# A change to a kernel

A Trainium2 kernel in Tile. Each change is traced through the code before it is run; then its result is given, and at the end why.

## The inputs

From the reference program:

~~~python
kernel_name = 'mk_seq_preln_d1_jaxref_r4_b75da5'
~~~

The reference program's inputs, by name, type and shape:

~~~text
L0_attn_x: float32 [4, 2048, 256]
L0_attn_Wq: float32 [256, 256]
L0_attn_bq: float32 [256]
L0_attn_Wk: float32 [256, 256]
L0_attn_bk: float32 [256]
L0_attn_Wv: float32 [256, 256]
L0_attn_bv: float32 [256]
L0_attn_Wo: float32 [256, 256]
L0_attn_bo: float32 [256]
L0_attn_prior_lambda: float32 []
L0_ffn_wqkv: float32 [2, 256, 1536]
L0_ffn_q_scale: float32 [2, 64]
L0_ffn_k_scale: float32 [2, 64]
L0_ffn_wo: float32 [2, 512, 256]
L0_ffn_ln_g: float32 [2, 256]
L0_ffn_ln_b: float32 [2, 256]
L0_ffn_w1: float32 [2, 256, 1364]
L0_ffn_b1: float32 [2, 1364]
L0_ffn_w2: float32 [2, 682, 256]
L0_ffn_b2: float32 [2, 256]
~~~

## The kernel

This version passes the check below. Parts that the changes do not touch are left out, as marked.

~~~python
from contextlib import ExitStack
import numpy as np
import concourse.bass as bass
import concourse.tile as tile
from concourse import mybir
from concourse._compat import with_exitstack
F32 = mybir.dt.float32
F32R = mybir.dt.float32r
BF16 = mybir.dt.bfloat16
AF = mybir.ActivationFunctionType
ALU = mybir.AluOpType
AX = mybir.AxisListType
PSUM = bass.MemoryType.PSUM
DRAM = bass.MemoryType.DRAM
P = 128
D = 256
B, N = 4, 2048
NC = N // P
QT = 512
NQT = N // QT
NH, HD = 16, 16
VS = HD + 1
VW = NH * VS + 16
KS, KM = 6 * HD, 6 * HD + 3
LEAD = 24
LEAST = 100
PROJECT_AT, XT_BUFS = 60, 4
REACH = 60
BAND = P + 2 * (REACH - 1)
DEPTH, LH, LD = 2, 8, 64
INNER = LH * LD
HID = 682
FULL = HID // P
TAIL = HID - FULL * P
TB = 64
NB = 2 * FULL + 1
EPS = 1e-5
SLOTS, ATTEND_AT, GATHER_AT, GLU_AT = 8, 10, 19, 54
MASKED = -1e30
C_MASK, C_ID = 0, 2 * P
C_BAND = 3 * P
C_ALL = C_BAND + BAND
def host_constants():
    i = np.arange(P)
    out = np.zeros((P, C_ALL), np.float32)
    out[:, C_MASK : C_MASK + P] = np.where(i[None, :] < i[:, None], MASKED, 0.0)
    out[:, C_MASK + P : C_MASK + 2 * P] = np.where(i[None, :] > i[:, None], MASKED, 0.0)
    out[:, C_ID : C_ID + P] = np.eye(P)
    d = np.abs(i[:, None] + (REACH - 1) - np.arange(BAND)[None, :]).astype(np.float32)
    prior = np.zeros_like(d)
    for period, weight, sigma in ((1.0, 0.8, 0.5), (30.0, 0.4, 2.0)):
        prior = prior + np.float32(weight) * np.exp(
            -((d - np.float32(period)) ** 2) / np.float32(2.0 * sigma**2)
        )
    out[:, C_BAND:] = prior
    return out
def rotary_tables():
    half = np.arange(0, LD, 2, dtype=np.float32)
    inv_freq = np.float32(1.0) / np.float32(10000.0) ** (half / np.float32(LD))
    t = np.arange(N, dtype=np.float32)
    freqs = t[:, None] * inv_freq[None, :]
    base = (half + np.float32(0.4 * LD)) / np.float32(1.4 * LD)
    power = (t - np.float32(N // 2)) / np.float32(P // 2)
    scale = base[None, :] ** power[:, None]
    cos, sin = np.cos(freqs), np.sin(freqs)
    out = np.stack([cos * scale, sin * scale, cos / scale, sin / scale], 1).astype(np.float32)
    return np.ascontiguousarray(out.reshape(NC, P, 4, LD // 2).transpose(1, 0, 2, 3))
class Timetable:
    def __init__(self):
        self.runs = {}
        self.slot = 0
    def add(self, gen, start, stride=1):
        self.runs.setdefault(start, []).append((gen, stride))
    def run(self, until=None):
        while self.runs and (until is None or self.slot < until):
            for gen, stride in self.runs.pop(self.slot, []):
                try:
                    next(gen)
                except StopIteration:
                    continue
                self.runs.setdefault(self.slot + stride, []).append((gen, stride))
            self.slot += 1
# ... lines 83 to 105 left out
):
    nc = tc.nc
    batches = x.shape[0]
    cp = ctx.enter_context(tc.tile_pool(name="const", bufs=1))
    small = ctx.enter_context(tc.tile_pool(name="small", bufs=4))
    dp = ctx.enter_context(tc.tile_pool(name="dram", bufs=1, space=DRAM))
    cst = cp.tile([P, C_BAND], F32, tag="cst", name="cst")
    nc.sync.dma_start(cst, consts[:, :C_BAND])
    mask = cst[:, C_MASK : C_MASK + 2 * P]
    ident = cst[:, C_ID : C_ID + P]
    nhalf = cp.tile([P, 16], F32, tag="nhalf", name="nhalf")
    nc.gpsimd.memset(nhalf, -0.5)
    def bf16_parts(dst, src, rest):
        nc.vector.tensor_copy(dst[0], src)
        nc.vector.tensor_tensor(rest, src, dst[0], ALU.subtract)
        nc.vector.tensor_copy(dst[1], rest)
        nc.vector.tensor_tensor(dst[2], rest, dst[1], ALU.subtract)
    lw, b1s, b2s, tables = [], [], [], []
    for l in range(DEPTH):
        w = {key: [P, 2, 2 * INNER] for key in "qkv"}
        w["wo"] = [P, 2, 4 * D]
        w["w1"] = [P, 2, 2 * NB * P]
        w["w2"] = [P, 2, (FULL + 1) * D]
        lw.append({key: dp.tile(v, F32, tag=f"{key}{l}", name=f"{key}{l}") for key, v in w.items()})
        b1s.append(cp.tile([P, NB], F32, tag=f"b1{l}", name=f"b1{l}"))
        b2s.append(cp.tile([P, D], F32, tag=f"b2{l}", name=f"b2{l}"))
        tables.append(dp.tile([P, NC, 4, LD], F32, tag=f"td{l}", name=f"td{l}"))
    def prepare_layers(wp, psum):
        def staged(width, name):
            return wp.tile([P, width], F32, tag="s", name=f"s_{name}")
        def store(s, dst, at, name):
            width = s.shape[1]
            h = wp.tile([P, width], F32R, tag="h", name=f"h_{name}")
            low = wp.tile([P, width], F32R, tag="l", name=f"l_{name}")
            tc.keep_in_program_order(nc.scalar.copy(h, s))
            tc.keep_in_program_order(
                nc.gpsimd.tensor_tensor(low, s, h.bitcast(F32), ALU.subtract)
            )
            yield
            nc.sync.dma_start(dst[:, 0, at : at + width], h.bitcast(F32))
            nc.sync.dma_start(dst[:, 1, at : at + width], low.bitcast(F32))
        for l in range(DEPTH):
# ... lines 148 to 151 left out
            lb = wp.tile([P, 2, 2], F32, tag="lb", name=f"lb{l}")
            sc = wp.tile([P, 2, LD], F32, tag="sc", name=f"sc{l}")
# ... lines 154 to 189 left out
            for c in range(0, NC, 2):
                rot = wp.tile([P, 2, 4, half], F32, tag="rot", name=f"rot{l}{c}", bufs=1)
                nc.sync.dma_start(rot, rotary[:, c : c + 2])
                tb = wp.tile([P, 2, 4, LD], F32, tag="tb", name=f"tb{l}{c}", bufs=1)
# ... lines 194 to 230 left out
            for i in range(0, FULL + 1, 2):
# ... lines 232 to 243 left out
                yield
    def inverse_root(dst, var, least, op):
        nc.vector.tensor_scalar(var, var, least, None, op)
        nc.gpsimd.tensor_tensor(dst, var, nhalf[:, : var.shape[1]], ALU.pow)
    def norm_stats(parts, name):
        n = len(parts)
        mv = small.tile([P, n, 2], F32, tag=f"mv{n}", name=f"mv_{name}")
        for i, pieces in enumerate(parts):
            st = small.tile([P, len(pieces), 6], F32, tag=f"st{len(pieces)}", name=f"st_{name}_{i}")
            for j, piece in enumerate(pieces):
                nc.vector.bn_stats(st[:, j, :], piece)
            nc.vector.bn_aggr(mv[:, i, :], st)
        var = small.tile([P, n], F32, tag=f"var{n}", name=f"var_{name}")
        nc.vector.tensor_copy(var, mv[:, :, 1])
        rstd = small.tile([P, n], F32, tag=f"rstd{n}", name=f"rstd_{name}")
        inverse_root(rstd, var, EPS, ALU.add)
        return mv, rstd
    def evacuate(h, l, ps):
        nc.scalar.copy(h, ps)
        nc.vector.tensor_tensor(l, ps, h.bitcast(F32), ALU.subtract)
    def dense(ps, lefts, rights, last=True, first=True):
        n = len(lefts)
        for k in range(n):
            (lh, ll), (rh, rl) = lefts[k], rights[k]
            for i, (a, c) in enumerate(((lh, rh), (lh, rl), (ll, rh))):
                nc.tensor.matmul(
                    ps, a, c, start=first and k == 0 and i == 0,
                    stop=last and k == n - 1 and i == 2,
                )
    def rows(t):
        return t.rearrange("c p d -> (c p) d")
    def group(t, g):
        return rows(t)[4 * g * P : (4 * g + 4) * P, :].rearrange("(c p) d -> p c d", p=P)
    def kept(key):
        return [
            dp.tile([NC, P, D], F32, tag=f"{key}{b}", name=f"{key}{b}") for b in range(batches)
        ]
    x1s, fs = kept("x1"), [kept(f"f{l}") for l in range(DEPTH)]
    def attention():
        with ExitStack() as es:
            xp = es.enter_context(tc.tile_pool(name="ax", bufs=2))
            hp = es.enter_context(tc.tile_pool(name="ah", bufs=1))
            sp = es.enter_context(tc.tile_pool(name="as", bufs=3))
            ep = es.enter_context(tc.tile_pool(name="ae", bufs=10))
            op = es.enter_context(tc.tile_pool(name="ao", bufs=2))
            lp = es.enter_context(tc.tile_pool(name="lw", bufs=2))
            p1 = es.enter_context(tc.tile_pool(name="p1", bufs=2, space=PSUM))
            p2 = es.enter_context(tc.tile_pool(name="p2", bufs=3, space=PSUM))
            pacc = es.enter_context(tc.tile_pool(name="pa", bufs=1, space=PSUM))
            def psum(name):
                return p2.tile([P, 512], F32, tag="ps", name=name)
            def load_x(b, g):
                t = xp.tile([P, 4, D], F32, tag="x", name=f"x{b}_{g}")
                nc.sync.dma_start(t, group(x[b].rearrange("(c p) d -> c p d", p=P), g))
                return t
            ident_b = hp.tile([P, P], BF16, tag="idb", name="ident_b")
            nc.vector.tensor_copy(ident_b, ident)
            lam_sb = hp.tile([P, 1], F32, tag="lam", name="lam_sb")
            nc.sync.dma_start(lam_sb, lam.partition_broadcast(P))
            bqk_sb = hp.tile([P, 2, 2], F32, tag="bqk", name="bqk_sb")
            nc.sync.dma_start(bqk_sb, bqk)
            nc.vector.tensor_scalar(bqk_sb[:, 0, :], bqk_sb[:, 0, :], 0.25, None, ALU.mult)
            bv_sb = hp.tile([P, D], F32, tag="bv", name="bv_sb")
            nc.sync.dma_start(bv_sb, bv.partition_broadcast(P))
            bo_sb = hp.tile([P, D], F32, tag="bo", name="bo_sb")
            nc.sync.dma_start(bo_sb, bo.partition_broadcast(P))
            band = hp.tile([P, BAND], F32, tag="band", name="band")
            nc.sync.dma_start(band, consts[:, C_BAND:])
            nc.vector.tensor_scalar(band, band, lam_sb, None, ALU.mult)
            band_b = hp.tile([P, 3, BAND], BF16, tag="bandb", name="band_b")
            rest = op.tile([P, QT], F32, tag="rest", name="rest_band")
            bf16_parts([band_b[:, i] for i in range(3)], band, rest[:, :BAND])
            w = hp.tile([P, 2, 4, 2, D], F32R, tag="w", name="aw")
            for i in range(4):
                s = op.tile([P, 2, D], F32, tag="o", name=f"ws{i}")
# ... lines 319 to 325 left out
            for i in range(2):
                v = hp.tile([P, NC, VW], F32, tag=f"v{i}", name=f"v{i}")
                by_head = v[:, :, : NH * VS].rearrange("p c (h d) -> p c h d", d=VS)
                nc.gpsimd.memset(by_head[:, :, :, HD : HD + 1], 1.0)
                nc.gpsimd.memset(v[:, :, NH * VS :], 0.0)
                vs.append((v, by_head))
            for i in range(3):
                t = hp.tile([P, N], BF16, tag=f"ks{i}", name=f"ks{i}")
                nc.gpsimd.memset(t[KS:KM, :], 1.0)
                kst.append(t)
            scratch = [
                [
                    [dp.tile([3, P, N], BF16, tag=f"sc{i}{m}{b}", name=f"sc{i}{m}_{b}") for m in range(2)]
# ... lines 339 to 343 left out
            def normed(b, g):
                xt = load_x(b, g)
                yield
                mv, rstd = norm_stats([[xt[:, i]] for i in range(4)], f"a{b}_{g}")
                neg = small.tile([P, 4], F32, tag="nmean", name=f"nmean_{b}_{g}")
                nc.vector.tensor_scalar(neg, mv[:, :, 0], -1.0, None, ALU.mult)
                for i in range(4):
                    nc.gpsimd.tensor_scalar(
                        xt[:, i], xt[:, i], neg[:, i : i + 1], rstd[:, i : i + 1], ALU.add, ALU.mult
                    )
                yield
                t = xts[b, g] = [
                    xp.tile([P, 2, QT], F32R, tag=f"xT{i}", name=f"xT{i}_{b}_{g}", bufs=XT_BUFS)
                    for i in range(2)
                ]
                for k in range(2):
                    ps = psum(f"xt_{b}_{g}_{k}")
                    for i in range(4):
                        nc.tensor.transpose(
                            ps[:, i * P : (i + 1) * P], xt[:, i, k * P : (k + 1) * P], ident
                        )
                    evacuate(t[0][:, k], t[1][:, k], ps)
                    yield
            def project_qk(b, i, m, g):
                name = f"{b}_{i}_{m}_{g}"
                ps = psum(f"pqk_{name}")
                xT = xts[b, g]
                feats = slice(m * P, (m + 1) * P)
                dense(
                    ps,
# ... lines 374 to 377 left out
                part = op.tile([P, 3, QT], BF16, tag="part", name=f"part_{name}", bufs=3)
                rest = op.tile([P, QT], F32, tag="rest", name=f"rest_{name}")
# ... lines 380 to 388 left out
                )
            def project_v(b, g, pair):
                c = 4 * g + 2 * pair
                xT = xts[b, g]
# ... lines 393 to 407 left out
            def projections(b, parts):
                for g in range(4):
                    if 0 in parts:
                        yield from normed(b, g)
                        for i in range(2):
                            yield from project_qk(b, i, 0, g)
                    if 1 in parts:
                        for i in range(2):
                            yield from project_qk(b, i, 1, g)
                        for pair in range(2):
                            yield from project_v(b, g, pair)
            qst = {}
            def load_head(h):
                b, own = divmod(h, NH)
                m, r = own // 8, slice((own % 8) * HD, (own % 8 + 1) * HD)
                q = qst[h] = sp.tile([P, N], BF16, tag="qs", name=f"qs_{h}")
                k = kst[h % 3]
                at = 0
                for n in (3, 2, 1):
# ... lines 427 to 434 left out
                    at += n * HD
            def in_band(first, at):
                off = at * P - (REACH - 1)
                lo, hi = max(first, off), min(first + QT, off + BAND)
                return lo - first, hi - first, lo - off, hi - off
            tops, negs = {}, {}
            def find_max(u, half):
                h, qc = divmod(u, NC)
                if half == 0 and qc == 0:
                    tops[h] = small.tile([P, NC, 2], F32, tag="tops", name=f"tops_{h}")
                q, k = qst[h], kst[h % 3]
                ps = p1.tile([P, 2, QT], F32, tag="s1", name=f"s1_{u}_{half}")
# ... lines 447 to 460 left out
            def negate(h):
                neg = small.tile([P, NC], F32, tag="neg", name=f"neg_{h}")
                nc.vector.tensor_reduce(neg, tops.pop(h), AX.X, ALU.max, negate=True)
                part = negs[h] = small.tile([P, 3, NC], BF16, tag="negp", name=f"negp_{h}")
                rest = small.tile([P, NC], F32, tag="negr", name=f"negr_{h}")
                bf16_parts([part[:, i] for i in range(3)], neg, rest)
            def place_max(h):
                part = negs.pop(h)
                pt = p2.tile([P, 2 * QT], BF16, tag="ps", name=f"mt_{h}")
                nc.tensor.transpose(pt[: 3 * NC, :P], part.rearrange("p a c -> p (a c)"), ident_b)
                row = small.tile([3 * NC, P], BF16, tag="row", name=f"row_{h}")
                nc.vector.tensor_copy(row, pt[: 3 * NC, :P])
                nc.sync.dma_start(
                    qst[h][KS:KM, :], row
                )
            es_, sums, accs, outs = {}, {}, {}, {}
            def by_dve(s, j):
                lo, hi = in_band(j * QT, s % NC)[:2]
                return hi - lo >= LEAST
# ... lines 480 to 495 left out
            def weights(s, j):
                e = es_[s, j] = ep.tile([P, QT], F32, tag="e", name=f"e_{s}_{j}")
                nc.scalar.activation(e, sums.pop((s, j)), AF.Exp)
            def weigh(s):
                h, kc = divmod(s, NC)
                b, own = divmod(h, NH)
                if kc == 0:
                    accs[h] = pacc.tile([P, QT], F32, tag="acc", name=f"acc_{h}")
                acc = accs[h]
                for j in range(NQT):
                    nc.tensor.matmul(
                        acc[32 * j : 32 * j + 32, :], vs[b % 2][0][:, kc, own * VS : own * VS + 32],
                        es_.pop((s, j)), start=kc == 0, stop=kc == NC - 1,
                    )
                if kc == NC - 1:
                    del qst[h]
                    o = outs[h] = op.tile([P, QT], F32, tag="o", name=f"o_{h}")
                    nc.scalar.copy(o, accs.pop(h))
            o_all = {}
            def normalize(h):
                b, own = divmod(h, NH)
                if own == 0:
                    o_all[b] = hp.tile([P, NC, D], F32, tag="oall", name=f"oall{b}")
# ... lines 519 to 525 left out
                inv = small.tile([P, NC, 1], F32, tag="inv", name=f"inv_{h}")
# ... lines 527 to 534 left out
            def residual(b):
                for g in range(4):
                    x1 = load_x(b, g)
                    oT = [
                        xp.tile([P, 2, QT], F32R, tag=f"xT{i}", name=f"oT{i}_{b}_{g}", bufs=XT_BUFS)
# ... lines 540 to 570 left out
                    neg = small.tile([P, 4], F32, tag="nmean", name=f"nmeanf_{b}_{g}")
                    nc.vector.tensor_scalar(neg, mv[:, :, 0], -1.0, None, ALU.mult)
                    f = xp.tile([P, 4, D], F32, tag="f", name=f"f_{b}_{g}", bufs=1)
# ... lines 574 to 624 left out
    def local_layers():
        with ExitStack() as es:
            fp = es.enter_context(tc.tile_pool(name="f", bufs=1))
            wp = es.enter_context(tc.tile_pool(name="fw", bufs=2))
            pp = es.enter_context(tc.tile_pool(name="fp", bufs=5, space=PSUM))
            pacc = es.enter_context(tc.tile_pool(name="fa", bufs=1, space=PSUM))
            def psum(name):
                return pp.tile([P, 512], F32, tag="ps", name=name)
            qzs = []
            for i in range(2):
                qz = fp.tile([P, 2, 4, P], F32, tag=f"qz{i}", name=f"lqz{i}")
                nc.gpsimd.memset(qz, 0.0)
                qzs.append(qz)
            ws = {}
            def load(l, keys):
                for key in keys:
                    src = lw[l][key]
                    t = fp.tile(list(src.shape), F32R, tag=f"w{key}", name=f"w{key}_{l}")
                    nc.sync.dma_start(t.bitcast(F32), src)
                    ws[l, key] = t
            def loading(l, keys):
                load(l, keys)
                yield
            fgs, shs, state, hts = {}, {}, {}, {}
            def fetch(l, b, g):
                name = f"{l}_{b}_{g}"
                t = fgs[l, b, g] = wp.tile([P, 4, D], F32, tag="fg", name=f"fg_{name}", bufs=4)
                nc.sync.dma_start(t, group(fs[l][b], g))
                sh = shs[l, b, g] = wp.tile([P, 4, P], F32, tag="sha", name=f"sha_{name}")
                flat = rows(fs[l][b])
                first = 4 * g * P - 1
                if g:
                    nc.sync.dma_start(
                        sh, flat[first : first + 4 * P, P:].rearrange("(c p) d -> p c d", p=P)
                    )
                else:
                    nc.gpsimd.memset(sh[0:1, 0, :], 0.0)
                    nc.sync.dma_start(sh[1:, 0, :], flat[: P - 1, P:])
                    nc.sync.dma_start(
# ... lines 664 to 666 left out
            def fetching(l, b, g):
                fetch(l, b, g)
                yield
            def spread(l, b, c):
                name = f"{l}_{b}_{c}"
                ht = hts[l, b, c] = [
                    wp.tile([P, 2, P], F32R, tag=f"ht{i}", name=f"ht{i}_{name}", bufs=3)
                    for i in range(2)
                ]
                ps = psum(f"ht_{name}").rearrange("p (k t) -> p k t", t=P)
                g, i = divmod(c, 4)
                for k in range(2):
                    src = shs[l, b, g][:, i, :] if k else fgs[l, b, g][:, i, :P]
                    nc.tensor.transpose(ps[:, k], src, ident)
                yield
                evacuate(ht[0], ht[1], ps[:, :2])
                yield
            def project(l, b, c):
                name = f"{l}_{b}_{c}"
                s = state[l, b, c] = {}
                ht = hts.pop((l, b, c))
                tb = wp.tile([P, 4, LD], F32, tag="tb", name=f"tb_{name}")
                nc.sync.dma_start(tb, tables[l][:, c])
                sq = wp.tile([P, 2, INNER], F32, tag="sq", name=f"sq_{name}", bufs=1)
                v = s["v"] = wp.tile([P, INNER], F32, tag="lv", name=f"lv_{name}", bufs=4)
                r = s["r"] = wp.tile([P, 2, LH, LD], F32, tag="r", name=f"r_{name}", bufs=2)
                t = wp.tile([P, 2, LH, LD], F32, tag="t", name=f"t_{name}", bufs=1)
                def product(i):
                    wt = ws[l, "qkv"[i]].rearrange("p a (k f) -> p a k f", k=2)
                    ps = psum(f"qkv_{name}_{i}")
                    dense(
                        ps,
                        [[ht[a][:, k] for a in range(2)] for k in range(2)],
                        [[wt[:, a, k] for a in range(2)] for k in range(2)],
                    )
                    return ps
                def scale(i, ps):
                    nc.scalar.activation(sq[:, i, :], ps, AF.Square)
                    src = ps.rearrange("p (h d) -> p h d", h=LH)
                    for dst, n in ((r, 2 * i), (t, 2 * i + 1)):
                        nc.vector.tensor_tensor(
                            dst[:, i], src, tb[:, n : n + 1, :].to_broadcast([P, LH, LD]), ALU.mult
                        )
                def rotate(i):
                    r4 = r[:, i].rearrange("p h (s d) -> p h s d", s=2)
                    t4 = t[:, i].rearrange("p h (s d) -> p h s d", s=2)
                    eng = nc.vector if i else nc.gpsimd
                    eng.tensor_tensor(r4[:, :, 0, :], r4[:, :, 0, :], t4[:, :, 1, :], ALU.subtract)
                    eng.tensor_tensor(r4[:, :, 1, :], r4[:, :, 1, :], t4[:, :, 0, :], ALU.add)
                pq = product(0)
                yield
                scale(0, pq)
                yield
                pk = product(1)
                rotate(0)
                yield
                scale(1, pk)
                yield
                pv = product(2)
                rotate(1)
                ss = small.tile([P, 2 * LH], F32, tag="ss", name=f"ss_{name}")
                nc.vector.tensor_reduce(
                    ss, sq.rearrange("p i (h d) -> p (i h) d", h=LH), AX.X, ALU.add
                )
                rn = small.tile([P, 2 * LH], F32, tag="rn", name=f"rn_{name}")
                inverse_root(rn, ss, 1e-24, ALU.max)
                yield
                nc.scalar.copy(v, pv)
                yield
                yield
                s["rn"] = small.tile([P, LH], F32, tag="rn8", name=f"rn8_{name}")
                nc.vector.tensor_scalar(s["rn"], rn[:, :LH], 8.0, None, ALU.mult)
                nc.vector.tensor_tensor(
                    r[:, 1], r[:, 1], rn[:, LH:].unsqueeze(2).to_broadcast([P, LH, LD]), ALU.mult
                )
                yield
            def attend(l, b, c):
                name = f"{l}_{b}_{c}"
                s = state[l, b, c]
                flat = s["r"].rearrange("p i h d -> p (i h d)")
                pq, pk = psum(f"qt_{name}"), psum(f"kt_{name}")
                for i, ps in enumerate((pq, pk)):
                    for pair in range(4):
                        at = i * INNER + pair * P
                        nc.tensor.transpose(
                            ps[:, pair * P : (pair + 1) * P], flat[:, at : at + P], ident
                        )
                yield
                qz = qzs[c % 2]
                kT = s["kT"] = wp.tile([P, 4, P], F32, tag="lkT", name=f"lkT_{name}")
                pq4 = pq.rearrange("p (a t) -> p a t", a=4)
                nc.scalar.copy(qz[:LD, 0], pq4[:LD])
                nc.scalar.copy(qz[LD:, 1], pq4[LD:])
                nc.vector.tensor_copy(kT, pk.rearrange("p (a t) -> p a t", a=4))
                yield
                first = 0 if c else P
                sim = s["p"] = wp.tile([P, LH, 2 * P], F32, tag="sim", name=f"sim_{name}")
                top = small.tile([P, LH], F32, tag="top", name=f"top_{name}")
                sums = small.tile([P, LH], F32, tag="sums", name=f"sums_{name}")
                inv = small.tile([P, LH], F32, tag="linv", name=f"linv_{name}")
                def product(pair):
                    ps = psum(f"sim_{name}_{pair}").rearrange("p (a t) -> p a t", a=2)
                    for par in range(2):
                        for k in range(2 if c else 1):
                            src = kT if k == 0 else state[l, b, c - 1]["kT"]
                            at = P * (1 - k)
                            nc.tensor.matmul(
                                ps[:, par, at : at + P], qz[:, par, pair, :], src[:, pair, :],
                                start=True, stop=True,
                            )
                    return ps
                def masked(pair, ps):
                    for par in range(2):
                        h = 2 * pair + par
                        nc.vector.tensor_tensor_reduce(
                            sim[:, h, first:], ps[:, par, first:], mask[:, first:], 1.0,
                            3.0 * MASKED, ALU.add, ALU.max, top[:, h : h + 1],
                        )
                def weights(i):
                    hs = slice(4 * i, 4 * i + 4)
                    nc.vector.scalar_tensor_tensor(
                        top[:, hs], top[:, hs], -1.0, s["rn"][:, hs], ALU.mult, ALU.mult
                    )
                    for h in range(4 * i, 4 * i + 4):
                        nc.scalar.activation(
                            sim[:, h, first:], sim[:, h, first:], AF.Exp,
                            bias=top[:, h : h + 1], scale=s["rn"][:, h : h + 1],
                            accum_out=sums[:, h : h + 1],
                        )
                def normalize(i):
                    hs = slice(4 * i, 4 * i + 4)
                    nc.vector.reciprocal(inv[:, hs], sums[:, hs])
                    for h in range(4 * i, 4 * i + 4, 2):
                        hs = slice(h, h + 2)
                        nc.gpsimd.tensor_tensor(
                            sim[:, hs, first:], sim[:, hs, first:],
                            inv[:, hs].unsqueeze(2).to_broadcast([P, 2, 2 * P - first]), ALU.mult,
                        )
                for pair in range(4):
                    ahead = product(pair)
                    if pair:
                        masked(pair - 1, ps)
                    if pair == 2:
                        weights(0)
                    ps = ahead
# ... lines 812 to 819 left out
            def gather(l, b, c):
                name = f"{l}_{b}_{c}"
                s = state[l, b, c]
                ks = (0, 1) if c else (1,)
                po = pacc.tile([P, 4, P], F32, tag="po", name=f"po_{name}")
                def turn(pair):
                    ps = psum(f"pT_{name}_{pair}").rearrange("p (a k t) -> p a k t", a=2, k=2)
                    for par in range(2):
                        for k in ks:
                            nc.tensor.transpose(
                                ps[:, par, k, :],
                                s["p"][:, 2 * pair + par, k * P : (k + 1) * P],
                                ident,
                            )
                    return ps
                def copied(pair, ps):
                    pT = wp.tile([P, 2, 2, P], F32, tag="pT", name=f"pT_{name}_{pair}", bufs=3)
                    copy = nc.vector.tensor_copy if pair % 2 else nc.scalar.copy
                    copy(pT[:, :, ks[0] :, :], ps[:, :, ks[0] :, :])
                    return pT
                def weigh(pair, pT):
                    for k in ks:
                        v = state[l, b, c - 1 + k]["v"]
                        for par in range(2):
                            h = 2 * pair + par
                            nc.tensor.matmul(
                                po[par * LD : (par + 1) * LD, pair, :],
                                v[:, h * LD : (h + 1) * LD],
                                pT[:, par, k, :],
                                start=k == ks[0],
                                stop=k == 1,
                            )
                pss, pts = {}, {}
                for i in range(6):
                    if i < 4:
                        pss[i] = turn(i)
                    if 0 <= i - 2:
                        weigh(i - 2, pts.pop(i - 2))
                    if 0 <= i - 1 < 4:
                        pts[i - 1] = copied(i - 1, pss.pop(i - 1))
                    yield
                oT = [
                    wp.tile([P, 4, P], F32R, tag=f"oT{i}", name=f"oT{i}_{name}", bufs=1)
                    for i in range(2)
                ]
                evacuate(oT[0], oT[1], po)
                yield
                yield
                wt = ws[l, "wo"].rearrange("p a (k f) -> p a k f", k=4)
                ps = psum(f"lo_{name}")
                dense(
                    ps[:, :D],
                    [[oT[a][:, k] for a in range(2)] for k in range(4)],
                    [[wt[:, a, k] for a in range(2)] for k in range(4)],
                )
                yield
                own = fgs[l, b, c // 4][:, c % 4, :]
                nc.vector.tensor_tensor(own, own, ps[:, :D], ALU.add)
                state.pop((l, b, c - 1), None)
                yield
            def glu(l, b, g):
                name = f"{l}_{b}_{g}"
                f = fgs[l, b, g]
                sh = wp.tile([P, 4, P], F32, tag="shg", name=f"shg_{name}", bufs=1)
# ... lines 884 to 895 left out
                hn = wp.tile([P, 2, 4, P], F32, tag="hn", name=f"hn_{name}", bufs=1)
# ... lines 897 to 905 left out
                ht = [
                    wp.tile([P, 2, QT], F32R, tag=f"gt{i}", name=f"gt{i}_{name}", bufs=1)
# ... lines 908 to 910 left out
                for k in range(2):
                    ps = psum(f"hnt_{name}_{k}")
                    pss.append(ps)
                    for i in range(4):
                        nc.tensor.transpose(ps[:, i * P : (i + 1) * P], hn[:, k, i, :], ident)
                    yield
                    evacuate(ht[0][:, k], ht[1][:, k], ps)
                w1 = ws[l, "w1"].rearrange("p a (k c f) -> p a k c f", k=2, f=P)
                w2 = ws[l, "w2"].rearrange("p a (k f) -> p a k f", k=FULL + 1)
                b1 = b1s[l]
                yield
                def expand(i):
                    ps = psum(f"w1_{name}_{i}")
                    dense(
                        ps,
                        [[w1[:, a, k, i, :] for a in range(2)] for k in range(2)],
                        [[ht[a][:, k] for a in range(2)] for k in range(2)],
                    )
                    return ps
                gates = []
                def gate(i, ps):
                    n = P if i < FULL else TB + TAIL
                    t = wp.tile([P, QT], F32, tag="gate", name=f"gate_{name}_{i}", bufs=FULL + 1)
                    nc.vector.tensor_scalar(
                        t[:n], ps[:n], b1[:n, FULL + i : FULL + i + 1], None, ALU.add
                    )
                    gates.append(t)
                def gelu(i):
                    t = gates[i]
                    if i < FULL:
                        nc.scalar.activation(t, t, AF.Gelu)
                    else:
                        tail = gates[FULL + 1]
                        nc.scalar.activation(tail[TB : TB + TAIL], t[:TAIL], AF.Gelu)
                for i in range(FULL + 2):
                    ahead = expand(FULL + i) if i <= FULL else None
                    if i:
                        gate(i - 1, ps)
                    ps = ahead
                    yield
                gates.append(
                    wp.tile([P, QT], F32, tag="gatel", name=f"gatel_{name}", bufs=1)
                )
                for i in range(FULL + 1):
                    gelu(i)
                yield
                pos = [pacc.tile([P, 2, D], F32, tag=f"w2{i}", name=f"w2{i}_{name}") for i in range(2)]
                def middle(i, ps):
                    t = gates[i]
                    rows = slice(0, P)
                    if i < FULL:
                        nc.vector.scalar_tensor_tensor(
                            t, ps, b1[:, i : i + 1], t, ALU.add, ALU.mult
                        )
                    else:
                        rows = slice(TB, TB + TAIL)
                        nc.vector.tensor_tensor(t[rows], t[rows], gates[FULL + 1][rows], ALU.mult)
                    mid = [
                        wp.tile([P, QT], F32R, tag=f"mid{a}", name=f"mid{a}_{name}_{i}")
                        for a in range(2)
                    ]
                    nc.scalar.copy(mid[0][rows], t[rows])
                    nc.gpsimd.tensor_tensor(
                        mid[1][rows], t[rows], mid[0][rows].bitcast(F32), ALU.subtract
                    )
                    return i, mid, rows
                def contract(i, mid, rows):
                    for t in range(4):
                        tok = slice(t * P, (t + 1) * P)
                        dense(
                            pos[t // 2][:, t % 2, :],
                            [[m[rows, tok] for m in mid]],
                            [[w2[rows, a, i] for a in range(2)]],
                            first=i == 0 and t % 2 == 0, last=i == FULL and t % 2 == 1,
                        )
                pss, mids = {}, {}
                for i in range(FULL + 4):
                    if i < FULL:
                        pss[i] = expand(i)
                    if 0 <= i - 3:
                        contract(*mids.pop(i - 3))
                    if 0 <= i - 1 <= FULL:
                        mids[i - 1] = middle(i - 1, pss.pop(i - 1, None))
                    yield
                    if i % 2:
                        yield
                for i in range(2):
                    c = slice(2 * i, 2 * i + 2)
                    res = wp.tile([P, 2, D], F32, tag="res", name=f"res_{name}_{i}")
                    nc.gpsimd.tensor_tensor(
                        res, f[:, c, :], b2s[l].unsqueeze(1).to_broadcast([P, 2, D]), ALU.add
                    )
                    if l == DEPTH - 1:
                        x1 = wp.tile([P, 2, D], F32, tag="x1", name=f"x1_{name}_{i}", bufs=1)
                        nc.sync.dma_start(x1, group(x1s[b], g)[:, c, :])
                        nc.gpsimd.tensor_tensor(res, res, x1, ALU.add)
                    nc.vector.tensor_tensor(res, res, pos[i], ALU.add)
                    if l == DEPTH - 1:
                        dst = out[b].rearrange("(c p) d -> c p d", p=P)
                    else:
                        dst = fs[l + 1][b]
                    nc.sync.dma_start(group(dst, g)[:, c, :], res)
                    yield
            load(0, ("q", "k", "v", "wo", "w1", "w2"))
            tt = Timetable()
            windows = [(l, b, c) for l in range(DEPTH) for b in range(batches) for c in range(NC)]
            AHEAD = 8
            for step, (l, b, c) in enumerate(windows):
                at = SLOTS * step + AHEAD
                if b == 0 and c == 0 and l:
                    tt.add(loading(l, ("q", "k", "v", "wo")), at)
                    tt.add(loading(l, ("w1", "w2")), at + GLU_AT)
                if c % 4 == 0:
                    tt.add(fetching(l, b, c // 4), max(0, at - 12))
# ... lines 1025 to 1035 left out
    def attn(name):
        return a[f"L0_attn_{name}"]
    def ffn(name):
        return a[f"L0_ffn_{name}"]
    def columns(v):
        return v.reshape(2, P).T
# ... lines 1042 to 1062 left out
def kernel(**inputs):
# ... lines 1064 to 1067 left out
    args = [
        nc.dram_tensor(f"in_{k}", v.shape, mybir.dt.from_np(v.dtype), kind="ExternalInput").ap()
        for k, v in arrays.items()
    ]
    args.append(nc.dram_tensor("out_0", (B, N, D), F32, kind="ExternalOutput").ap())
# ... lines 1073 to 1077 left out
~~~

## The check

Each version is built for the chip and then run in the instruction-level simulator with its race detector on. The run must end, and the outputs must be finite and agree with the reference within bounds. A version can fail by a data race, a semaphore race, a deadlock, NaN or inf, wrong values, a read of memory that it has not written, or a refusal by the build. The simulator fills memory that was never written with NaN and refuses most reads of bytes that still belong to an earlier tile. Tile gives a tile its slot at its first write; tiles of one tag take their slots in the order in which the code first writes them, while other ready work may be reordered; a deadlock over slots is found when the kernel is built. The race detector takes semaphore waits and drains, with what follows from them, as order. Queue order serves between TensorE's matmuls and transposes, except in the row-tile case below; on another engine it does not order a compute instruction's write after an earlier compute instruction's read, whatever the distance. It also counts as data races, when nothing orders them, two engines on one PSUM bank and 32-partition quadrant, reads included; two matmuls from different row tiles of one tiling mode into one bank and quadrant; and two Pool instructions in which different Q7 cores both read or both write the same 16 partitions, the cores being counted from each operand's start partition. A wait on an engine's compute instruction covers its earlier compute instructions. Most reads of SBUF or PSUM bytes last written under another tensor's name are refused, padding included.

## Change 1, to the kernel above

~~~diff
--- before.py
+++ after.py
@@ -35,15 +35,16 @@
 TB = 64
 NB = 2 * FULL + 1
 EPS = 1e-5
-SLOTS, ATTEND_AT, GATHER_AT, GLU_AT = 8, 10, 19, 54
+SLOTS, ATTEND_AT, GATHER_AT, GLU_AT = 8, 10, 20, 55
 MASKED = -1e30
-C_MASK, C_ID = 0, 2 * P
-C_BAND = 3 * P
+C_MASK, C_ID = 0, 3 * P
+C_BAND = 4 * P
 C_ALL = C_BAND + BAND
 def host_constants():
     i = np.arange(P)
     out = np.zeros((P, C_ALL), np.float32)
-    out[:, C_MASK : C_MASK + P] = np.where(i[None, :] < i[:, None], MASKED, 0.0)
+    for at in (0, 2 * P):
+        out[:, C_MASK + at : C_MASK + at + P] = np.where(i[None, :] < i[:, None], MASKED, 0.0)
     out[:, C_MASK + P : C_MASK + 2 * P] = np.where(i[None, :] > i[:, None], MASKED, 0.0)
     out[:, C_ID : C_ID + P] = np.eye(P)
     d = np.abs(i[:, None] + (REACH - 1) - np.arange(BAND)[None, :]).astype(np.float32)
@@ -111,7 +112,7 @@
     dp = ctx.enter_context(tc.tile_pool(name="dram", bufs=1, space=DRAM))
     cst = cp.tile([P, C_BAND], F32, tag="cst", name="cst")
     nc.sync.dma_start(cst, consts[:, :C_BAND])
-    mask = cst[:, C_MASK : C_MASK + 2 * P]
+    mask = cst[:, C_MASK : C_MASK + 3 * P]
     ident = cst[:, C_ID : C_ID + P]
     nhalf = cp.tile([P, 16], F32, tag="nhalf", name="nhalf")
     nc.gpsimd.memset(nhalf, -0.5)
@@ -347,8 +348,9 @@
                 mv, rstd = norm_stats([[xt[:, i]] for i in range(4)], f"a{b}_{g}")
                 neg = small.tile([P, 4], F32, tag="nmean", name=f"nmean_{b}_{g}")
                 nc.vector.tensor_scalar(neg, mv[:, :, 0], -1.0, None, ALU.mult)
+                eng = nc.gpsimd if b else nc.vector
                 for i in range(4):
-                    nc.gpsimd.tensor_scalar(
+                    eng.tensor_scalar(
                         xt[:, i], xt[:, i], neg[:, i : i + 1], rstd[:, i : i + 1], ALU.add, ALU.mult
                     )
                 yield
@@ -630,11 +632,10 @@
             pacc = es.enter_context(tc.tile_pool(name="fa", bufs=1, space=PSUM))
             def psum(name):
                 return pp.tile([P, 512], F32, tag="ps", name=name)
-            qzs = []
-            for i in range(2):
-                qz = fp.tile([P, 2, 4, P], F32, tag=f"qz{i}", name=f"lqz{i}")
-                nc.gpsimd.memset(qz, 0.0)
-                qzs.append(qz)
+            qst = [fp.tile([P, 2, 4, P], F32R, tag=f"q{i}", name=f"lq{i}") for i in range(2)]
+            kh = fp.tile([P, 2, 2, 4, P], F32R, tag="kh", name="lkh")
+            kl = fp.tile([P, 2, 4, P], F32R, tag="kl", name="lkl")
+            own = (slice(0, LD), slice(LD, P))
             ws = {}
             def load(l, keys):
                 for key in keys:
@@ -687,10 +688,10 @@
                 ht = hts.pop((l, b, c))
                 tb = wp.tile([P, 4, LD], F32, tag="tb", name=f"tb_{name}")
                 nc.sync.dma_start(tb, tables[l][:, c])
-                sq = wp.tile([P, 2, INNER], F32, tag="sq", name=f"sq_{name}", bufs=1)
                 v = s["v"] = wp.tile([P, INNER], F32, tag="lv", name=f"lv_{name}", bufs=4)
                 r = s["r"] = wp.tile([P, 2, LH, LD], F32, tag="r", name=f"r_{name}", bufs=2)
-                t = wp.tile([P, 2, LH, LD], F32, tag="t", name=f"t_{name}", bufs=1)
+                ss = small.tile([P, 2 * LH], F32, tag="ss", name=f"ss_{name}")
+                ts = {}
                 def product(i):
                     wt = ws[l, "qkv"[i]].rearrange("p a (k f) -> p a k f", k=2)
                     ps = psum(f"qkv_{name}_{i}")
@@ -701,16 +702,19 @@
                     )
                     return ps
                 def scale(i, ps):
-                    nc.scalar.activation(sq[:, i, :], ps, AF.Square)
+                    sq = wp.tile([P, LH, LD], F32, tag="sq", name=f"sq_{name}_{i}", bufs=1)
+                    t = ts[i] = wp.tile([P, LH, LD], F32, tag="t", name=f"t_{name}_{i}", bufs=1)
                     src = ps.rearrange("p (h d) -> p h d", h=LH)
-                    for dst, n in ((r, 2 * i), (t, 2 * i + 1)):
+                    nc.scalar.activation(sq, src, AF.Square)
+                    for dst, n in ((r[:, i], 2 * i), (t, 2 * i + 1)):
                         nc.vector.tensor_tensor(
-                            dst[:, i], src, tb[:, n : n + 1, :].to_broadcast([P, LH, LD]), ALU.mult
-                        )
+                            dst, src, tb[:, n : n + 1, :].to_broadcast([P, LH, LD]), ALU.mult
+                        )
+                    nc.vector.tensor_reduce(ss[:, i * LH : (i + 1) * LH], sq, AX.X, ALU.add)
                 def rotate(i):
                     r4 = r[:, i].rearrange("p h (s d) -> p h s d", s=2)
-                    t4 = t[:, i].rearrange("p h (s d) -> p h s d", s=2)
-                    eng = nc.vector if i else nc.gpsimd
+                    t4 = ts[i].rearrange("p h (s d) -> p h s d", s=2)
+                    eng = nc.gpsimd
                     eng.tensor_tensor(r4[:, :, 0, :], r4[:, :, 0, :], t4[:, :, 1, :], ALU.subtract)
                     eng.tensor_tensor(r4[:, :, 1, :], r4[:, :, 1, :], t4[:, :, 0, :], ALU.add)
                 pq = product(0)
@@ -724,10 +728,6 @@
                 yield
                 pv = product(2)
                 rotate(1)
-                ss = small.tile([P, 2 * LH], F32, tag="ss", name=f"ss_{name}")
-                nc.vector.tensor_reduce(
-                    ss, sq.rearrange("p i (h d) -> p (i h) d", h=LH), AX.X, ALU.add
-                )
                 rn = small.tile([P, 2 * LH], F32, tag="rn", name=f"rn_{name}")
                 inverse_root(rn, ss, 1e-24, ALU.max)
                 yield
@@ -752,14 +752,27 @@
                             ps[:, pair * P : (pair + 1) * P], flat[:, at : at + P], ident
                         )
                 yield
-                qz = qzs[c % 2]
-                kT = s["kT"] = wp.tile([P, 4, P], F32, tag="lkT", name=f"lkT_{name}")
+                q, at = qst[c % 2], c % 2
                 pq4 = pq.rearrange("p (a t) -> p a t", a=4)
-                nc.scalar.copy(qz[:LD, 0], pq4[:LD])
-                nc.scalar.copy(qz[LD:, 1], pq4[LD:])
-                nc.vector.tensor_copy(kT, pk.rearrange("p (a t) -> p a t", a=4))
-                yield
-                first = 0 if c else P
+                pk4 = pk.rearrange("p (a t) -> p a t", a=4)
+                for par in range(2):
+                    r, other = own[par], own[1 - par]
+                    nc.scalar.copy(kh[r, par, at], pk4[r])
+                    nc.sync.dma_start(
+                        kh[other, par, at].bitcast(F32), kh[r, par, at].bitcast(F32)
+                    )
+                    nc.scalar.copy(q[r, par], pq4[r])
+                    nc.vector.tensor_tensor(
+                        q[other, par], pq4[r], q[r, par].bitcast(F32), ALU.subtract
+                    )
+                    nc.vector.tensor_tensor(
+                        kl[r, at], pk4[r], kh[r, par, at].bitcast(F32), ALU.subtract
+                    )
+                yield
+                yield
+                width = 2 * P if c else P
+                windows = slice(0, 2 if c else 1)
+                masks = mask[:, P * (1 - at) : P * (1 - at) + width]
                 sim = s["p"] = wp.tile([P, LH, 2 * P], F32, tag="sim", name=f"sim_{name}")
                 top = small.tile([P, LH], F32, tag="top", name=f"top_{name}")
                 sums = small.tile([P, LH], F32, tag="sums", name=f"sums_{name}")
@@ -767,19 +780,21 @@
                 def product(pair):
                     ps = psum(f"sim_{name}_{pair}").rearrange("p (a t) -> p a t", a=2)
                     for par in range(2):
-                        for k in range(2 if c else 1):
-                            src = kT if k == 0 else state[l, b, c - 1]["kT"]
-                            at = P * (1 - k)
-                            nc.tensor.matmul(
-                                ps[:, par, at : at + P], qz[:, par, pair, :], src[:, pair, :],
-                                start=True, stop=True,
-                            )
+                        r = own[par]
+                        nc.tensor.matmul(
+                            ps[:, par, :width], q[:, par, pair, :], kh[:, par, windows, pair, :],
+                            start=True, stop=False,
+                        )
+                        nc.tensor.matmul(
+                            ps[:, par, :width], q[r, par, pair, :], kl[r, windows, pair, :],
+                            start=False, stop=True,
+                        )
                     return ps
                 def masked(pair, ps):
                     for par in range(2):
                         h = 2 * pair + par
                         nc.vector.tensor_tensor_reduce(
-                            sim[:, h, first:], ps[:, par, first:], mask[:, first:], 1.0,
+                            sim[:, h, :width], ps[:, par, :width], masks, 1.0,
                             3.0 * MASKED, ALU.add, ALU.max, top[:, h : h + 1],
                         )
                 def weights(i):
@@ -789,7 +804,7 @@
                     )
                     for h in range(4 * i, 4 * i + 4):
                         nc.scalar.activation(
-                            sim[:, h, first:], sim[:, h, first:], AF.Exp,
+                            sim[:, h, :width], sim[:, h, :width], AF.Exp,
                             bias=top[:, h : h + 1], scale=s["rn"][:, h : h + 1],
                             accum_out=sums[:, h : h + 1],
                         )
@@ -799,8 +814,8 @@
                     for h in range(4 * i, 4 * i + 4, 2):
                         hs = slice(h, h + 2)
                         nc.gpsimd.tensor_tensor(
-                            sim[:, hs, first:], sim[:, hs, first:],
-                            inv[:, hs].unsqueeze(2).to_broadcast([P, 2, 2 * P - first]), ALU.mult,
+                            sim[:, hs, :width], sim[:, hs, :width],
+                            inv[:, hs].unsqueeze(2).to_broadcast([P, 2, width]), ALU.mult,
                         )
                 for pair in range(4):
                     ahead = product(pair)
@@ -820,7 +835,7 @@
             def gather(l, b, c):
                 name = f"{l}_{b}_{c}"
                 s = state[l, b, c]
-                ks = (0, 1) if c else (1,)
+                ks = (0, 1) if c else (0,)
                 po = pacc.tile([P, 4, P], F32, tag="po", name=f"po_{name}")
                 def turn(pair):
                     ps = psum(f"pT_{name}_{pair}").rearrange("p (a k t) -> p a k t", a=2, k=2)
@@ -833,21 +848,21 @@
                             )
                     return ps
                 def copied(pair, ps):
-                    pT = wp.tile([P, 2, 2, P], F32, tag="pT", name=f"pT_{name}_{pair}", bufs=3)
+                    pT = wp.tile([P, 2, 2, P], F32, tag="pT", name=f"pT_{name}_{pair}")
                     copy = nc.vector.tensor_copy if pair % 2 else nc.scalar.copy
-                    copy(pT[:, :, ks[0] :, :], ps[:, :, ks[0] :, :])
+                    copy(pT[:, :, : len(ks), :], ps[:, :, : len(ks), :])
                     return pT
                 def weigh(pair, pT):
                     for k in ks:
-                        v = state[l, b, c - 1 + k]["v"]
+                        v = state[l, b, c if k == c % 2 else c - 1]["v"]
                         for par in range(2):
                             h = 2 * pair + par
                             nc.tensor.matmul(
                                 po[par * LD : (par + 1) * LD, pair, :],
                                 v[:, h * LD : (h + 1) * LD],
                                 pT[:, par, k, :],
-                                start=k == ks[0],
-                                stop=k == 1,
+                                start=k == 0,
+                                stop=k == ks[-1],
                             )
                 pss, pts = {}, {}
                 for i in range(6):
@@ -931,8 +946,8 @@
                 def gate(i, ps):
                     n = P if i < FULL else TB + TAIL
                     t = wp.tile([P, QT], F32, tag="gate", name=f"gate_{name}_{i}", bufs=FULL + 1)
-                    nc.vector.tensor_scalar(
-                        t[:n], ps[:n], b1[:n, FULL + i : FULL + i + 1], None, ALU.add
+                    nc.scalar.activation(
+                        t[:n], ps[:n], AF.Identity, bias=b1[:n, FULL + i : FULL + i + 1]
                     )
                     gates.append(t)
                 def gelu(i):
@@ -949,7 +964,7 @@
                     ps = ahead
                     yield
                 gates.append(
-                    wp.tile([P, QT], F32, tag="gatel", name=f"gatel_{name}", bufs=1)
+                    wp.tile([P, QT], F32, tag="res", name=f"gatel_{name}")
                 )
                 for i in range(FULL + 1):
                     gelu(i)
~~~

### Trace

1. Hunks in order.
- Constants: `GATHER_AT, GLU_AT` become 20, 55. The mask grows to 3P columns, `C_ID` = 384, `C_BAND` = 512.
- `host_constants`: the "previous" mask sits at columns 0 and 256, the "own" mask at 128.
- `mask` covers 384 columns of `cst`.
- `normed`: VectorE does the normalisation for b = 0.
- `qzs` and its memsets go. New in pool `fp`: `qst` (two F32R [P,2,4,P]), `kh` [P,2,2,4,P], `kl` [P,2,4,P], and `own`.
- `project`: tags `sq` and `t` become per-i tiles with bufs=1, `ss` is reduced per half, `rotate` runs on GpSimd.
- `attend`: tag `lkT` goes, q and k are split high/low, an SBUF-to-SBUF DMA fills `kh[other]`, one more `yield`.
- `product`: two matmuls per `par` into one `ps` tile, K=128 then K=64.
- `masked`, `weights`, `normalize`: `[:width]` replaces `[first:]`.
- `gather`: `ks`, `pT` bufs 3 to 2, choice of v, start/stop flags.
- `gate` moves to ScalarE Identity. `gatel` takes tag `res`.

2. Masks and windows. Window k of `kh` holds the chunk with parity k.
- c=0: at=0, `masks` = columns 128:256, the own mask, on window 0.
- c=1: at=1, columns 0:256 = previous, own. Window 0 holds chunk 0, window 1 holds chunk 1.
- c=2: at=0, columns 128:384 = own, previous. Window 0 holds chunk 2, window 1 holds chunk 1.
- c=15 behaves as c=1.
In `weigh`, `c if k == c % 2 else c - 1` picks the same pairing. At c=0 of a new batch only window 0 is read, so the stale window 1 is not touched. The indexing is consistent.

3. The split product. For par=0, `q[0:64,0]` = q_hi and `q[64:128,0]` = q_lo. `kh[0:64,0,at]` = k_hi and the DMA copies it to rows 64:128. The first matmul gives q_hi·k_hi + q_lo·k_hi, the second adds `q[r, par]`·`kl[r]` = q_hi·k_lo. par=1 mirrors this. Every byte read is written first under the same name: both halves of `q` and `kh` per par, both halves of `kl[:, at]` over the two par trips. No memset is needed any more.

4. Operand legality. `tensor_tensor(q[other, par], pq4[r], q[r, par]...)` has one PSUM input and one SBUF input, both starting at partition `r.start`, and writes 64 partitions at the other half. The rule on two SBUF inputs in different quadrants does not apply with one SBUF input. Whether the builder accepts the shifted output, the Trainium skill does not say. The DMA bitcasts both sides to F32, so it does not cast, as `load` also writes F32R tiles through `bitcast(F32)`. The output `ps[:, par, :width]` has at most 256 columns, inside one bank.

5. Accumulation flags in `product`. One bank holds par=0 at columns 0:256 and par=1 at 256:512. Order: A0 start, B0 accumulate, A1 start, B1 accumulate. A1 clears the bits of the bank only after the par=0 group has ended, and the data stays. B1 finds bits set by A1. In `weigh`, par=0 and par=1 write partitions 0:64 and 64:128, different quadrants, and `start=k == 0` opens each group. The flags hold.

6. Row tiles in `product`. Do two row tiles write the same bank and quadrants without a wait?
- B0: `q[0:64, 0, pair, :]`, `kl[0:64, ...]`, K=64 from partition 0, output 128 partitions of bank X.
- A1: K=128, full array, bank X.
- B1: `q[64:128, 1, pair, :]`, `kl[64:128, ...]`, K=64 from partition 64, output 128 partitions of bank X.
The Trainium skill, "TensorE: Matmul & The Clock Gate", says the row position of a tile follows the start partition of its operands. So B0 and B1 are row tiles 0 and 64 of one tiling mode, 64 rows by 128 columns. The Trainium skill, "PSUM — Partial Sum Buffer", says different row tiles may not access one bank at the same time and that software has to synchronise them. The check counts this pair as a race, and it does not take queue order across row tiles. Tile gives two TensorE instructions queue order only.

7. Does a wait order B1 after B0? It needs a semaphore wait that follows from the completion of B0.
- B1 and A1 wait on ScalarE, VectorE and the DMA for `q`, `kh`, `kl`. Those writers depend on the transposes `pq`, `pk` and on earlier readers, all traced before `product(0)`.
- The PSUM slot release for `ps` precedes A0, hence B0.
- `masked(pair - 1, ps)` reads the previous tile and is traced after `product(pair)`. No TensorE instruction inside `product` waits on it.
- A1 lies between the two, but it is linked to B0 and to B1 by queue order alone. Only if the detector chained B0 to A1 to B1 through queue order would the pair count as ordered, and the check excludes queue order across row tiles.
The earlier code avoided this pair by zero-padding `qz`, so every matmul in `product` was K=128. The single K=64 base tile in `contract` (`rows = slice(TB, TB + TAIL)`) has no sibling row tile. The pair is unordered at l=0, b=0, c=0, pair=0, and on every later trip.

8. Slots, which the build decides earlier.
- `t`, bufs=1: `rotate(0)` is traced before `scale(1, pk)`, so t_0 is released by GpSimd work that needs nothing later. `sq_0` is released by its reduce inside `scale(0)`.
- `pT`, bufs=2: trip i traces `weigh(i - 2)` before `copied(i - 1)`. pT_2 is written at i=3, after `weigh(0)` at i=2 freed pT_0.
- `res`, bufs=2: `gatel` is last read by `middle(FULL)`, before res_0 and res_1 are written. res_1 reuses the slot of `gatel`. The next `gatel` waits for res_0's store.
No cycle shows in the printed lines. The tail of `attend` and the timetable lines are left out.

9. Schedule. `attend` gains one yield and `GATHER_AT` one slot. The writes to `kh` for c+1 come at slot 11+8 = 19 relative to c, while c's products start at slot 13 and take about four slots. The writes for c+1 overwrite window (c+1)%2, the chunk c−1, after its last traced reader.

10. Space, bytes per partition. Added: `kh` 8192, `kl` 4096, `cst` 512, tag `res` 2048 each either way, 0. `qst` equals `qzs`, 8192. Removed: `lkT` 4096, `sq` 2048, `t` 2048, `pT` 2048, `gatel` 2048. The local phase changes by 12800 − 12288 = +512. The attention phase grows by 512 through `cst`. The full total cannot be formed from the printed lines.

11. The rest. VectorE `tensor_scalar` with two F32 pointer scalars is legal. Identity is a filler function of the table sets, and its bias is an SBUF [n,1] operand. ScalarE and VectorE on `pq`, `pk` share banks, and Tile serialises two engines on one bank of a tensor.

12. Weighing. A refusal at build, for 512 more bytes or for the shifted VectorE output, is possible but not shown by any printed line. Values, initialisation and slots close. The pair B0 and B1 in `product` writes one bank and all four quadrants from row tiles 0 and 64 with no wait between them, on every schedule. The forecast is a data race, reported at the first `product` of the local layers.

Verdict before the run: it fails with a data race (chance of passing: 22 in 100).

### Result

The version failed with a data race.

~~~text
PsumBankConflict: PSUM bank conflict (core 0): PE WRITE(sim_0_0_0_0_38705) and the earlier PE WRITE(sim_0_0_0_0_38705) both use PSUM bank 2, partitions 0-31, and nothing orders them: the earlier instruction is PE instruction #27488 and engine PE is only synchronized with PE instructions through #27484. PSUM collision: two Tensor Engine matmuls from different row tiles (stationary operands at SBUF partitions 0 and 64, tiling mode 64x128) write the same PSUM bank quadrant (partitions 0-127 and 0-127) without ordering. The PE array runs different row tiles of one tiling mode concurrently; on trn2 this is NRT error 1004 (PSUM_COLLISION) at 4 or more fp32 columns per matmul and silently wrong sums at 1-2 columns.
Prior Instruction I-38707 :  PE Matmult wait:S[DVE_49]>=4415 out=[dt.float32@sim_0_0_0_0_38705_set:[[512, 128], [1, 128]]] in=[dt.float32r@lkl_38549_set:[[1024, 64], [1, 128]], dt.float32r@lq0_38546_set:[[1024, 64], [1, 128]]] start_tensor_calc=False stop_tensor_calc=True tile_size=(64, 128) tile_position=(0, 0)  update:S[PE_49]++1
Current Instruction I-38709 :  PE Matmult wait:S[DVE_49]>=4418 out=[dt.float32@sim_0_0_0_0_38705_set+256:[[512, 128], [1, 128]]] in=[dt.float32r@lkl_38549_set+65536:[[1024, 64], [1, 128]], dt.float32r@lq0_38546_set+66048:[[1024, 64], [1, 128]]] start_tensor_calc=False stop_tensor_calc=True tile_size=(64, 128) tile_position=(64, 0)  update:S[PE_49]++1
~~~

## Trying a fix

Steps 6 and 7 found this fault: I-38707 and I-38709 are B0 and B1, 64x128 matmuls from partitions 0 and 64 into bank 2, with PE synchronized only through #27484. A repair must keep each bank to one row tile; grouping heads by parity needs no memory.

~~~diff
--- before.py
+++ after.py
@@ -780,20 +780,23 @@
                 def product(pair):
                     ps = psum(f"sim_{name}_{pair}").rearrange("p (a t) -> p a t", a=2)
-                    for par in range(2):
-                        r = own[par]
+                    par = pair % 2
+                    r = own[par]
+                    for j in range(2):
+                        src = pair - par + j
                         nc.tensor.matmul(
-                            ps[:, par, :width], q[:, par, pair, :], kh[:, par, windows, pair, :],
+                            ps[:, j, :width], q[:, par, src, :], kh[:, par, windows, src, :],
                             start=True, stop=False,
                         )
                         nc.tensor.matmul(
-                            ps[:, par, :width], q[r, par, pair, :], kl[r, windows, pair, :],
+                            ps[:, j, :width], q[r, par, src, :], kl[r, windows, src, :],
                             start=False, stop=True,
                         )
                     return ps
                 def masked(pair, ps):
-                    for par in range(2):
-                        h = 2 * pair + par
+                    par = pair % 2
+                    for j in range(2):
+                        h = 2 * (pair - par + j) + par
                         nc.vector.tensor_tensor_reduce(
-                            sim[:, h, :width], ps[:, par, :width], masks, 1.0,
+                            sim[:, h, :width], ps[:, j, :width], masks, 1.0,
                             3.0 * MASKED, ALU.add, ALU.max, top[:, h : h + 1],
                         )
~~~

Each `ps` tile now takes K=64 matmuls from one row tile only. A later tile in that bank waits for the `masked` reads, which follow the earlier matmuls. Trips 0 and 1 still cover heads 0 to 3 before `weights(0)`, trips 2 and 3 heads 4 to 7. No tile, byte or slot is added. The remaining risk is a second fault, in values or in another race, that the first one hid; the left-out tail of `attend` likely calls `masked` unchanged. Chance of passing: 83 in 100.

The patched version passed the check.

The pass confirms that with the K=64 matmuls of each `ps` bank on one row tile the collision is gone, and that heads and values stay right, though the patched version was not run on a chip. It cures the fault: no order or byte is added and nothing of the change is given up. That the left-out tail calls `masked` unchanged was a guess. The try's "must keep each bank to one row tile" is too strict: a semaphore wait that orders B1 after B0 would also answer the message. Zero rows in a full-height `kl` would also remove the pair, for 4096 more bytes per partition; that was not run, and nothing printed shows that the bytes fit.

## Why change 1 failed

The message and the PSUM page that step 6 cites agree on the rule: different row tiles of one tiling mode need explicit synchronisation to write one bank and quadrant. The original kernel zero-padded `qz`, so the local layers' score matmuls were all K=128.

Whether the K=128 matmul traced between the pair keeps them apart on a chip was not run.

The trace in hindsight. Steps 6 and 7 decided it: they named the pair and its first occurrence, and found no wait between its members.

Step 7 is false in "single K=64 base tile in `contract`": `TAIL` = 682 − 640 = 42, so that tile has K=42 from partition 64. The conclusion is unaffected.

Step 9 rested on left-out lines for slots 13 and 19 and guessed "about four slots".

The build accepted the shifted VectorE output of step 4, the 512 extra bytes of step 10 and the slot counts of step 8. The K=128 matmul traced between the pair did not order it for the detector. The trace named no second fault, and the run of the patched version showed none.

To carry over. When a change puts matmuls on operand slices that start at different partitions, as here with K=64 from partitions 0 and 64, check whether two different row tiles of one tiling mode write the same PSUM bank and quadrant with no semaphore wait between them. Disjoint columns and queue order do not separate different row tiles of one tiling mode.
